# A change to a kernel

A Trainium2 kernel in Tile for eight cores. Each change is traced through the code before it is run; then its result is given, and at the end why.

## The reference

~~~python
import numpy as np
import jax
import jax.numpy as jnp
def _softmax(x, axis=-1):
    return jax.nn.softmax(x, axis=axis)
def _gelu(x):
    return jax.nn.gelu(x, approximate=True)
def _silu(x):
    return jax.nn.silu(x)
def _sigmoid(x):
    return jax.nn.sigmoid(x)
def _layernorm(x, axis=-1, eps=1e-05):
    m = jnp.mean(x, axis=axis, keepdims=True)
    v = jnp.var(x, axis=axis, keepdims=True)
    return (x - m) / jnp.sqrt(v + eps)
def _scatter_add(tgt, idx, src, axis=0):
    return tgt.at[idx].add(src)
def _segment_sum(src, seg, n):
    return jax.ops.segment_sum(src, seg, n)
kernel_name = 'mk_xattn_seq_d1_seqx_r2_40f633'
def setup_float32(seed: int=0):
    np.random.seed(seed)
    _w = jnp.asarray
    def _rec_inputs():
        import jax
        import jax.numpy as jnp
        _rk = jax.random.key(0)
        x = -0.000719 + 1.001 * jax.random.normal(jax.random.fold_in(_rk, 1), (2, 2048, 640), jnp.float32)
        _lenS = 2048 - jax.random.randint(jax.random.fold_in(_rk, 7), (2,), 0, max(1, 2048 // 4) + 1, jnp.int32)
        _lenS2 = 154 - jax.random.randint(jax.random.fold_in(_rk, 8), (2,), 0, max(1, 154 // 4) + 1, jnp.int32)
        _ctx_2048P = jax.random.normal(jax.random.fold_in(_rk, 11), (2, 16, 1024), jnp.float32)
        _ctx_2048c = jax.random.dirichlet(jax.random.fold_in(_rk, 511), 0.3 * jnp.ones((16,), jnp.float32), (2, 154))
        _ctx_2048t = jnp.einsum('bsk,bkd->bsd', _ctx_2048c, _ctx_2048P)
        _ctx_2048t = _ctx_2048t * jax.lax.rsqrt(jnp.mean(jnp.square(_ctx_2048t)) + 1e-12) * 0.953939
        ctx_2048 = 0.00257118 + 0.99863 * (_ctx_2048t + 0.3 * jax.random.normal(jax.random.fold_in(_rk, 611), (2, 154, 1024), jnp.float32))
        fside_S_0 = jax.random.uniform(jax.random.fold_in(_rk, 12), (2048,), jnp.float32, 0.0, 0.999706)
        return (x, ctx_2048, fside_S_0)
    x, ctx_2048, fside_S_0 = _rec_inputs()
    def _L0_xattn_setup():
        import jax, jax.numpy as jnp
        import numpy as np
        HEADS = 20
        NUM_TOKENS = 4
        IP_SCALE = 1.0
        SEM_SCALE = 0.5
        RESCALE = 1.0
        EPS = 1e-12
        def _l2norm(x, axis=-1):
            n = jnp.sqrt(jnp.sum(x * x, axis=axis, keepdims=True))
            return x / jnp.maximum(n, EPS)
        key = jax.random.key(0)
        ks = jax.random.split(key, 10)
        B, S, C = (2, 512, 640)
        T, E = (81, 1024)
        inp = {'hidden_states': jax.random.normal(ks[0], (B, S, C), jnp.float32), 'encoder_hidden_states': jax.random.normal(ks[1], (B, T, E), jnp.float32), 'spatial_mask': jax.random.uniform(ks[2], (S,), jnp.float32), 'W_q': jax.random.normal(ks[3], (C, C), jnp.float32) * C ** (-0.5), 'W_k': jax.random.normal(ks[4], (E, C), jnp.float32) * E ** (-0.5), 'W_v': jax.random.normal(ks[5], (E, C), jnp.float32) * E ** (-0.5), 'W_k_ip': jax.random.normal(ks[6], (E, C), jnp.float32) * E ** (-0.5), 'W_v_ip': jax.random.normal(ks[7], (E, C), jnp.float32) * E ** (-0.5), 'W_out': jax.random.normal(ks[8], (C, C), jnp.float32) * C ** (-0.5), 'b_out': jnp.zeros((C,), jnp.float32)}
        return inp
    _L0_xattn_all = _L0_xattn_setup()
    _L0_xattn_in = {k: v for k, v in _L0_xattn_all.items() if k in ('W_q', 'W_k', 'W_v', 'W_k_ip', 'W_v_ip', 'W_out', 'b_out')}
    del _L0_xattn_all
    return {'x': x, 'ctx_2048': ctx_2048, 'fside_S_0': fside_S_0, 'L0_xattn_W_q': _L0_xattn_in['W_q'], 'L0_xattn_W_k': _L0_xattn_in['W_k'], 'L0_xattn_W_v': _L0_xattn_in['W_v'], 'L0_xattn_W_k_ip': _L0_xattn_in['W_k_ip'], 'L0_xattn_W_v_ip': _L0_xattn_in['W_v_ip'], 'L0_xattn_W_out': _L0_xattn_in['W_out'], 'L0_xattn_b_out': _L0_xattn_in['b_out']}
def reference_float32(x, ctx_2048, fside_S_0, L0_xattn_W_q, L0_xattn_W_k, L0_xattn_W_v, L0_xattn_W_k_ip, L0_xattn_W_v_ip, L0_xattn_W_out, L0_xattn_b_out):
    import jax
    import jax.numpy as jnp
    def _L0_xattn_ref(hidden_states, encoder_hidden_states, spatial_mask, W_q, W_k, W_v, W_k_ip, W_v_ip, W_out, b_out):
        import jax, jax.numpy as jnp
        import numpy as np
        HEADS = 20
        NUM_TOKENS = 4
        IP_SCALE = 1.0
        SEM_SCALE = 0.5
        RESCALE = 1.0
        EPS = 1e-12
        def _l2norm(x, axis=-1):
            n = jnp.sqrt(jnp.sum(x * x, axis=axis, keepdims=True))
            return x / jnp.maximum(n, EPS)
        B, S, C = hidden_states.shape
        H = HEADS
        Dh = C // H
        attn_scale = Dh ** (-0.5)
        residual = hidden_states
        text_ehs = encoder_hidden_states[:, :-NUM_TOKENS]
        ip_ehs = encoder_hidden_states[:, -NUM_TOKENS:]
        def heads(x):
            return x.reshape(B, -1, H, Dh).transpose(0, 2, 1, 3)
        q = heads(hidden_states @ W_q)
        k_t = heads(text_ehs @ W_k)
        v_t = heads(text_ehs @ W_v)
        scores_t = jnp.einsum('bhsd,bhtd->bhst', q, k_t) * attn_scale
        probs_t = jax.nn.softmax(scores_t, axis=-1)
        text_out = jnp.einsum('bhst,bhtd->bhsd', probs_t, v_t)
        text_out = text_out.transpose(0, 2, 1, 3).reshape(B, S, C)
        k_ip = heads(ip_ehs @ W_k_ip)
        v_ip = heads(ip_ehs @ W_v_ip)
        attn_scores = jnp.einsum('bhsd,bhnd->bhsn', q, k_ip) * attn_scale
        qsem = jnp.einsum('bhst,bte->bhse', probs_t, text_ehs)
        qsem = _l2norm(qsem)
        ip_n = _l2norm(ip_ehs)
        sem = jnp.einsum('bhse,bne->bhsn', qsem, ip_n)
        sem = jax.lax.stop_gradient(sem)
        fused = attn_scores + SEM_SCALE * sem
        probs_ip = jax.nn.softmax(fused, axis=-1)
        probs_ip = probs_ip * spatial_mask[None, None, :, None]
        ip_out = jnp.einsum('bhsn,bhnd->bhsd', probs_ip, v_ip)
        ip_out = ip_out.transpose(0, 2, 1, 3).reshape(B, S, C)
        out = text_out + IP_SCALE * ip_out
        out = out @ W_out + b_out
        out = out + residual
        return out / RESCALE
    x = _L0_xattn_ref(x, ctx_2048, fside_S_0, L0_xattn_W_q, L0_xattn_W_k, L0_xattn_W_v, L0_xattn_W_k_ip, L0_xattn_W_v_ip, L0_xattn_W_out, L0_xattn_b_out)
    return x
_drawn_inputs = setup_float32
def setup_float32(seed=0):
    import zlib
    import numpy as np
    out = dict(_drawn_inputs(seed))
    spreads = {'L0_xattn_b_out': (0.0, 0.1)}
    factors = {}
    for name, (base, spread) in spreads.items():
        noise = np.random.default_rng([zlib.crc32(name.encode()), seed]).standard_normal(out[name].shape)
        drawn = base * np.exp(spread * noise) if base else spread * noise
        out[name] = jnp.asarray(drawn.astype(out[name].dtype))
    for name, factor in factors.items():
        out[name] = (out[name] * factor).astype(out[name].dtype)
    return out
def setup_inputs():
    return {k: jnp.asarray(v).astype(jnp.bfloat16) for k, v in setup_float32(0).items()}
def reference(**inputs):
    out = reference_float32(**{k: v.astype(jnp.float32) for k, v in inputs.items()})
    return jax.tree.map(lambda v: v.astype(jnp.bfloat16), out)
~~~

## The kernel

This version passes the check below. Lines that stand in the diff are not repeated here, as marked.

~~~python
from concourse import mybir
import concourse.bass as bass
from concourse.libnrt import PhysicalAddress, get_dma_mask_from_physical, logical_to_physical_core_id
F32 = mybir.dt.float32
BF = mybir.dt.bfloat16
AF = mybir.ActivationFunctionType
ALU = mybir.AluOpType
# ... lines 8 to 13 stand in the diff
def input_shard_spec():
    return {
        "x": ("core_a", QUARTER, None),
        "ctx_2048": ("core_a", None, None),
        "fside_S_0": (QUARTER,),
        "L0_xattn_W_k": (None, QUARTER),
        "L0_xattn_W_v": (None, QUARTER),
        "L0_xattn_W_k_ip": (None, QUARTER),
        "L0_xattn_W_v_ip": (None, QUARTER),
    }
def _phys(arm, rank):
    base = arm.logical - arm.logical % 8
    return logical_to_physical_core_id(base + rank, arm.node_id_4, trn_type="TRN2")
def kernel(tc, ins, outs):
    nc = tc.nc
    out = outs[0]
    x = ins["x"].rearrange("b s c -> (b s) c").rearrange("(p k) c -> p k c", k=4)
    ctx = ins["ctx_2048"].rearrange("b t e -> (b t) e")
    out_t = out.rearrange("b s c -> (b s) c").rearrange("(r p k) c -> p r k c", p=128, k=4)
    with (
        tc.sbuf_pool(name="const", bufs=1) as cp,
        tc.sbuf_pool(name="work", bufs=2) as wp,
        tc.sbuf_pool(name="emp", bufs=7) as ep,
        tc.psum_pool(name="psc", bufs=2) as psc,
        tc.psum_pool(name="pgm", bufs=2) as pgm,
# ... lines 39 to 50 stand in the diff
        xs = ct([128, 4, 640], BF, "xs")
        bias = ct([128, 640], BF, "bias")
# ... lines 53 to 77 stand in the diff
        vipt = ct([128, 480], BF, "vipt")
        gbd = ct([128, 128], BF, "gbd")
# ... lines 80 to 124 stand in the diff
        recv = [ct([128, 8, 640], BF, f"recv{i}") for i in range(4)]
        mine = [ct([128, 640], BF, f"mine{i}") for i in range(4)]
        with tc.collective(replica_groups=GROUPS, shared_outs=[kT[:], vm4[:], vl4[:], *[r[:] for r in recv]], sems=5) as cc:
            for arm in tc.SwitchCoreId([ET.Pool]):
                r = arm.logical % 8
                b, q = r // 4, r % 4
                me = _phys(arm, r)
                taken = 0
                transfers = []
                for q2 in range(4):
                    to = _phys(arm, b * 4 + q2)
                    pa = PhysicalAddress.from_phys(to, node_id=arm.node_id_4)
                    free = get_dma_mask_from_physical(me, to) & ~taken
                    es = [e for e in range(16) if free >> e & 1][:4]
                    assert len(es) == 4
                    m = sum(1 << e for e in es)
                    taken |= m
                    def D(ap):
                        return bass.Dst(ap, rid=pa.rid, pnc=pa.pnc, write_sem=cc.sems[4].sem)
                    transfers.append(bass.RemoteDMATransfer(
                        dma_engine_mask=m,
                        pieces=[([kts[:]], [D(kT[32 * q:32 * q + 32])]),
                                ([vms[:]], [D(vm4[:, q, :])]),
                                ([vls[:]], [D(vl4[32 * q:32 * q + 22, :])])],
# ... lines 149 to 329 stand in the diff
                    root = _phys(arm, 0)
                    masks = [get_dma_mask_from_physical(_phys(arm, q), root) for q in range(8)]
                    if r == 0:
                        nc.sync.dma_start(out=out_t[:, 0, i, :], in_=mine[i][:])
                        cc.wait_inc(cc.sems[i], sum(bin(m).count("1") for m in masks[1:]), acquire=[recv[i][:]])
                        nc.sync.dma_start(out=out_t[:, 1:8, i, :], in_=recv[i][:, 1:8, :])
                    else:
# ... lines 337 to 346 stand in the diff
~~~

## The check

Each version is built for the chip and then run in the instruction-level simulator with its race detector on. The run must end, and the outputs must be finite and agree with the reference within bounds. A version can fail by a data race, a semaphore race, a deadlock, NaN or inf, wrong values, a read of memory that it has not written, or a refusal by the build. The simulator fills memory that was never written with NaN and refuses most reads of bytes that still belong to an earlier tile. Tile gives a tile its slot at its first write; tiles of one tag take their slots in the order in which the code first writes them, while other ready work may be reordered; a deadlock over slots is found when the kernel is built.

## Change 1, to the kernel above

~~~diff
--- before.py
+++ after.py
@@ -8,6 +8,7 @@
 AX = mybir.AxisListType
 ET = mybir.EngineType
 EPS2 = 1e-24
+LNS = 2.0 ** 20
 SCALE = 32 ** -0.5
 GROUPS = [list(range(8))]
 QUARTER = ("core_b", "hbm")
@@ -39,12 +40,13 @@
         tc.psum_pool(name="pgl", bufs=1) as pgl,
         tc.psum_pool(name="pvz", bufs=1) as pvz,
         tc.psum_pool(name="pmi", bufs=1) as pmi,
+        tc.manual_schedule(engines={ET.PE, ET.Activation, ET.DVE, ET.Pool, ET.SP}),
     ):
         def ct(shape, dt, name):
             return cp.tile(shape, dt, name=name)
+        V, A, T, P = nc.vector, nc.scalar, nc.tensor, nc.gpsimd
         ctxm = ct([128, 1024], BF, "ctxm")
         ctxl = ct([26, 1024], BF, "ctxl")
-        ctxip = ct([4, 1024], BF, "ctxip")
         wk, wv, wki, wvi = (ct([128, 8, 160], BF, n) for n in ("wk", "wv", "wki", "wvi"))
         wq = ct([128, 5, 640], BF, "wq")
         wout = ct([128, 5, 640], BF, "wout")
@@ -53,25 +55,22 @@
         mask = ct([128, 4], BF, "mask")
         nc.sync.dma_start(out=ctxm[:], in_=ctx[0:128, :])
         nc.scalar.dma_start(out=ctxl[:], in_=ctx[128:154, :])
-        for t, n, eng in ((wk, "L0_xattn_W_k", nc.sync), (wv, "L0_xattn_W_v", nc.scalar),
-                          (wki, "L0_xattn_W_k_ip", nc.sync), (wvi, "L0_xattn_W_v_ip", nc.scalar)):
-            eng.dma_start(out=t[:], in_=ins[n].rearrange("(p k) c -> p k c", k=8))
-        nc.scalar.dma_start(out=ctxip[:], in_=ctx[150:154, :])
+        for t, n in ((wk, "L0_xattn_W_k"), (wv, "L0_xattn_W_v"), (wki, "L0_xattn_W_k_ip"), (wvi, "L0_xattn_W_v_ip")):
+            nc.sync.dma_start(out=t[:], in_=ins[n].rearrange("(p k) c -> p k c", k=8))
         nc.sync.dma_start(out=xs[:], in_=x)
-        nc.scalar.dma_start(out=wq[:], in_=ins["L0_xattn_W_q"].rearrange("(p k) c -> p k c", k=5))
+        nc.sync.dma_start(out=wq[:], in_=ins["L0_xattn_W_q"].rearrange("(p k) c -> p k c", k=5))
+        nc.sync.dma_start(out=mask[:], in_=ins["fside_S_0"].rearrange("(p k) -> p k", k=4))
         wo = ins["L0_xattn_W_out"].rearrange("(j g d) c -> j d g c", j=4, g=5)
         for j in range(4):
             nc.sync.dma_start(out=wout[32 * j:32 * j + 32], in_=wo[j])
         nc.sync.dma_start(out=bias[:], in_=ins["L0_xattn_b_out"][:].partition_broadcast(128))
-        nc.scalar.dma_start(out=mask[:], in_=ins["fside_S_0"].rearrange("(p k) -> p k", k=4))
+        warm = ct([128, 512], BF, "warm")
+        V.memset(warm[:], 0.0)
         ident = ct([128, 128], BF, "ident")
-        nc.gpsimd.memset(ident[:], 0.0)
-        nc.gpsimd.affine_select(out=ident[:], in_=ident[:], compare_op=ALU.not_equal, fill=1.0,
-                                base=0, pattern=[[-1, 128]], channel_multiplier=1)
-        mhalf = ct([128, 20], F32, "mhalf")
-        nc.gpsimd.memset(mhalf[:], -0.5)
+        P.memset(ident[:], 0.0)
+        P.affine_select(out=ident[:], in_=ident[:], compare_op=ALU.not_equal, fill=1.0,
+                        base=0, pattern=[[-1, 128]], channel_multiplier=1)
         ones = ct([128, 1], BF, "ones")
-        nc.vector.memset(ones[:], 1.0)
         kz = ct([128, 5, 4, 128], BF, "kz")
         kbd = ct([128, 5, 128], BF, "kbd")
         kip = ct([128, 5, 16], BF, "kip")
@@ -80,45 +79,73 @@
         bdv = ct([128, 5, 148], BF, "bdv")
         g2ml = ct([128, 32], BF, "g2ml")
         bdone = ct([128, 4], BF, "bdone")
-        nc.gpsimd.memset(kz[:], 0.0)
-        nc.gpsimd.memset(bdv[:], 0.0)
+        vmm = ct([128, 4, 5, 37], BF, "vmm")
+        V.memset(ones[:], 1.0)
         for t in (kbd, kip, vipt, gbd, g2ml, bdone):
-            nc.vector.memset(t[:], 0.0)
+            V.memset(t[:], 0.0)
         for j in range(4):
-            nc.vector.memset(bdone[32 * j:32 * j + 32, j:j + 1], 1.0)
-        vmm = ct([128, 4, 5, 37], BF, "vmm")
-        nc.gpsimd.memset(vmm[:, :, :, 36:37], 1.0)
+            V.memset(bdone[32 * j:32 * j + 32, j:j + 1], 1.0)
+        P.memset(bdv[:], 0.0)
+        P.memset(vmm[:, :, :, 36:37], 1.0)
+        for j in range(4):
+            P.memset(bdv[32 * j:32 * j + 22, :, 37 * j + 36:37 * j + 37], 1.0)
+        P.memset(kz[:], 0.0)
+        A.preload_act_table_set("natural_log_exp_and_others")
+        pw = psc.tile([128, 512], F32, name="sc")
+        for _ in range(8):
+            T.matmul(pw[:], lhsT=warm[:, 0:128], rhs=warm[:], start=True, stop=True)
         ctxT = ct([128, 8, 154], BF, "ctxT")
         for hf in range(2):
-            pt = psc.tile([128, 4, 154], BF, name="sc")
+            pt = pgm.tile([128, 4, 154], BF, name="gm")
             for k4 in range(4):
                 k = hf * 4 + k4
-                nc.tensor.transpose(pt[:, k4, 0:128], ctxm[:, k::8], ident[:])
-                nc.tensor.transpose(pt[:, k4, 128:154], ctxl[:, k::8], ident[0:26, 0:26])
+                T.transpose(pt[:, k4, 0:128], ctxm[:, k::8], ident[:])
+                T.transpose(pt[:, k4, 128:154], ctxl[:, k::8], ident[0:26, 0:26])
             if hf == 0:
-                nc.vector.tensor_copy(ctxT[:, 0:4, :], pt[:])
+                V.tensor_copy(ctxT[:, 0:4, :], pt[:])
             else:
-                nc.scalar.copy(ctxT[:, 4:8, :], pt[:])
+                A.copy(ctxT[:, 4:8, :], pt[:])
+        junk = ct([26, 1024], BF, "junk")
+        ssq = ct([26, 1], F32, "ssq")
+        A.activation(junk[:], ctxl[:], AF.Square, accum_out=ssq[:])
+        V.tensor_scalar(ssq[:], ssq[:], EPS2, None, ALU.max)
+        rip = ct([26, 1], F32, "rip")
+        A.activation(rip[:], ssq[:], AF.Ln, scale=LNS)
+        A.activation(rip[:], rip[:], AF.Exp, scale=-0.5)
+        rsel = ct([26, 4], BF, "rsel")
+        V.tensor_scalar(rsel[:], ident[0:26, 22:26], rip[:], LNS ** 0.5, ALU.mult, ALU.mult)
+        sel = ct([26, 4, 32], BF, "sel")
+        V.memset(sel[:], 0.0)
+        V.tensor_copy(sel[0:22, :, 0:22], ident[0:22, 0:22].unsqueeze(1).to_broadcast([22, 4, 22]))
         kts = ct([32, 5, 158], BF, "kts")
         vms = ct([128, 160], BF, "vms")
         vls = ct([22, 160], BF, "vls")
-        pk = pgm.tile([128, 158], F32, name="gm")
-        pk5 = pgm.tile([32, 158], F32, name="gm")
+        pk = pvz.tile([128, 158], F32, name="vza")
+        pk5 = pvz.tile([32, 158], F32, name="vzb")
         for dst, c0, c1 in ((pk, 0, 128), (pk5, 128, 160)):
-            for w, lo, hi, t0, t1 in ((wk, 0, 150, 0, 150), (wki, 150, 154, 150, 154), (wvi, 154, 158, 150, 154)):
+            for k in range(8):
+                T.matmul(dst[:, 0:150], lhsT=wk[:, k, c0:c1], rhs=ctxT[:, k, 0:150], start=k == 0, stop=k == 7)
+        pv = psc.tile([128, 160], F32, name="sc")
+        pvl = psc.tile([22, 160], F32, name="sc")
+        for k in range(8):
+            T.matmul(pv[:], lhsT=ctxT[:, k, 0:128], rhs=wv[:, k, :], start=k == 0, stop=k == 7)
+        A.copy(vms[:], pv[:])
+        for k in range(8):
+            T.matmul(pvl[:], lhsT=ctxT[:, k, 128:150], rhs=wv[:, k, :], start=k == 0, stop=k == 7)
+        V.tensor_copy(vls[:], pvl[:])
+        pg = pgm.tile([128, 150], F32, name="gm")
+        for k in range(8):
+            T.matmul(pg[:], lhsT=ctxT[:, k, 0:128], rhs=ctxT[:, k, 0:150], start=k == 0, stop=k == 7)
+        gmm = ct([128, 128], BF, "gmm")
+        A.copy(gmm[:], pg[:, 0:128])
+        A.mul(g2ml[:, 0:22], pg[:, 128:150], 2.0)
+        for w, lo in ((wki, 150), (wvi, 154)):
+            for dst, c0, c1 in ((pk, 0, 128), (pk5, 128, 160)):
                 for k in range(8):
-                    nc.tensor.matmul(dst[:, lo:hi], lhsT=w[:, k, c0:c1], rhs=ctxT[:, k, t0:t1], start=k == 0, stop=k == 7)
+                    T.matmul(dst[:, lo:lo + 4], lhsT=w[:, k, c0:c1], rhs=ctxT[:, k, 150:154], start=k == 0, stop=k == 7)
         for g in range(4):
-            (nc.vector.tensor_copy if g % 2 else nc.scalar.copy)(kts[:, g, :], pk[32 * g:32 * g + 32, :])
-        nc.vector.tensor_copy(kts[:, 4, :], pk5[:])
-        pv = pvz.tile([128, 160], F32, name="vza")
-        pvl = pvz.tile([22, 160], F32, name="vzb")
-        for k in range(8):
-            nc.tensor.matmul(pv[:], lhsT=ctxT[:, k, 0:128], rhs=wv[:, k, :], start=k == 0, stop=k == 7)
-        for k in range(8):
-            nc.tensor.matmul(pvl[:], lhsT=ctxT[:, k, 128:150], rhs=wv[:, k, :], start=k == 0, stop=k == 7)
-        nc.scalar.copy(vms[:], pv[:])
-        nc.vector.tensor_copy(vls[:], pvl[:])
+            (V.tensor_copy if g % 2 else A.copy)(kts[:, g, :], pk[32 * g:32 * g + 32, :])
+        V.tensor_copy(kts[:, 4, :], pk5[:])
         kT = ct([128, 5, 158], BF, "kT")
         vm4 = ct([128, 4, 160], BF, "vm4")
         vl4 = ct([128, 160], BF, "vl4")
@@ -149,181 +176,208 @@
                     ))
                 cc.remote_dma_fused(transfers)
             cc.wait_inc(cc.sems[4], 16, acquire=[kT[:], vm4[:], vl4[:]])
-            gmm = ct([128, 128], BF, "gmm")
-            pg = psc.tile([128, 150], F32, name="sc")
+            pgx = pgm.tile([26, 154], F32, name="gm")
             for k in range(8):
-                nc.tensor.matmul(pg[:], lhsT=ctxT[:, k, 0:128], rhs=ctxT[:, k, 0:150], start=k == 0, stop=k == 7)
-            nc.scalar.copy(gmm[:], pg[:, 0:128])
-            nc.scalar.mul(g2ml[:, 0:22], pg[:, 128:150], 2.0)
-            sq = ct([4, 1024], F32, "sq")
-            ssq = ct([4, 1], F32, "ssq")
-            nc.vector.tensor_tensor(sq[:], ctxip[:], ctxip[:], ALU.mult)
-            nc.vector.tensor_reduce(ssq[:], sq[:], axis=AX.X, op=ALU.add)
-            nc.vector.tensor_scalar(ssq[:], ssq[:], EPS2, None, ALU.max)
-            rip = ct([4, 1], F32, "rip")
-            nc.gpsimd.tensor_tensor(rip[:], ssq[:], mhalf[0:4, 0:1], ALU.pow)
-            pm = psc.tile([4, 150], F32, name="sc")
-            for k in range(8):
-                nc.tensor.matmul(pm[:], lhsT=ctxT[:, k, 150:154], rhs=ctxT[:, k, 0:150], start=k == 0, stop=k == 7)
-            mts = ct([4, 150], BF, "mts")
-            nc.vector.tensor_scalar(mts[:], pm[:], rip[:], None, ALU.mult)
-            pl = psc.tile([22, 26], F32, name="sc")
-            for k in range(8):
-                nc.tensor.matmul(pl[:, 0:22], lhsT=ctxT[:, k, 128:150], rhs=ctxT[:, k, 128:150], start=k == 0, stop=k == 7)
-            nc.tensor.matmul(pl[:, 22:26], lhsT=mts[:, 128:150], rhs=ident[0:4, 0:4], start=True, stop=True)
-            gls = ct([22, 26], BF, "gls")
-            nc.vector.tensor_copy(gls[:], pl[:])
-            sel = ct([22, 4, 32], BF, "sel")
-            nc.vector.tensor_copy(sel[:], ident[0:22, 0:32].unsqueeze(1).to_broadcast([22, 4, 32]))
-            pr = psc.tile([128, 26], F32, name="sc")
-            nc.tensor.matmul(pr[:], lhsT=sel[:].rearrange("p a b -> p (a b)"), rhs=gls[:], start=True, stop=True)
+                T.matmul(pgx[:], lhsT=ctxT[:, k, 128:154], rhs=ctxT[:, k, 0:154], start=k == 0, stop=k == 7)
+            gx = ct([26, 154], BF, "gx")
+            V.tensor_copy(gx[:], pgx[:])
+            xT = ct([128, 5, 512], BF, "xT")
+            def xtr(k):
+                pt = psc.tile([128, 512], BF, name="sc")
+                for st in range(4):
+                    T.transpose(pt[:, st * 128:(st + 1) * 128], xs[:, st, k::5], ident[:])
+                (V.tensor_copy if k % 2 == 0 else A.copy)(xT[:, k, :], pt[:])
+            xtr(0)
+            xtr(1)
+            pmm = pmi.tile([128, 4], F32, name="mi")
+            T.matmul(pmm[:], lhsT=gx[:, 0:128], rhs=rsel[:], start=True, stop=True)
+            V.tensor_copy(vmm[:].rearrange("p a b c -> p (a b) c")[:, :, 32:36], pmm[:].unsqueeze(1).to_broadcast([128, 20, 4]))
+            xtr(2)
+            pl = pmi.tile([22, 4], F32, name="mi")
+            T.matmul(pl[:], lhsT=gx[:, 128:150], rhs=rsel[:], start=True, stop=True)
+            gls = ct([26, 26], BF, "gls")
+            V.memset(gls[:], 0.0)
+            V.tensor_copy(gls[0:22, 0:22], gx[0:22, 128:150])
+            V.tensor_copy(gls[0:22, 22:26], pl[:])
+            xtr(3)
+            xtr(4)
+            pr = pmi.tile([128, 26], F32, name="mi")
+            T.matmul(pr[:], lhsT=sel[:].rearrange("p a b -> p (a b)"), rhs=gls[:], start=True, stop=True)
             for j in range(4):
-                P = slice(32 * j, 32 * j + 32)
-                nc.vector.tensor_copy(gbd[P, 32 * j:32 * j + 22], pr[P, 0:22])
-                nc.vector.tensor_copy(bdv[P, :, 37 * j + 32:37 * j + 36], pr[P, 22:26].unsqueeze(1).to_broadcast([32, 5, 4]))
-                nc.gpsimd.memset(bdv[32 * j:32 * j + 22, :, 37 * j + 36:37 * j + 37], 1.0)
-            pmm = psc.tile([128, 4], F32, name="sc")
-            nc.tensor.matmul(pmm[:], lhsT=mts[:, 0:128], rhs=ident[0:4, 0:4], start=True, stop=True)
-            nc.vector.tensor_copy(vmm[:].rearrange("p a b c -> p (a b) c")[:, :, 32:36], pmm[:].unsqueeze(1).to_broadcast([128, 20, 4]))
+                R = slice(32 * j, 32 * j + 32)
+                V.tensor_copy(gbd[R, 32 * j:32 * j + 22], pr[R, 0:22])
+                V.tensor_copy(bdv[R, :, 37 * j + 32:37 * j + 36], pr[R, 22:26].unsqueeze(1).to_broadcast([32, 5, 4]))
             wqp = ct([128, 5, 5, 128], BF, "wqp")
             for k in range(5):
-                (nc.vector if k % 2 == 0 else nc.gpsimd).tensor_copy(
+                (P if k in (1, 3) else V).tensor_copy(
                     wqp[:, k].rearrange("p g (j d) -> p g j d", d=32),
                     wq[:, k, :].rearrange("p (j g d) -> p g j d", j=4, g=5))
-            xT = ct([128, 5, 512], BF, "xT")
-            for k in range(5):
-                pt = pgm.tile([128, 512], BF, name="gm")
-                for st in range(4):
-                    nc.tensor.transpose(pt[:, st * 128:(st + 1) * 128], xs[:, st, k::5], ident[:])
-                (nc.vector.tensor_copy if k % 2 else nc.scalar.copy)(xT[:, k, :], pt[:])
             qT = ct([128, 5, 512], BF, "qT")
-            for g in range(5):
+            def qproj(g):
                 pq = pgm.tile([128, 512], F32, name="gm")
-                for k in range(5):
-                    nc.tensor.matmul(pq[:], lhsT=wqp[:, k, g, :], rhs=xT[:, k, :], start=k == 0, stop=k == 4)
-                (nc.vector.tensor_copy if g % 2 else nc.scalar.copy)(qT[:, g, :], pq[:])
+                for k in (0, 2, 4, 1, 3):
+                    T.matmul(pq[:], lhsT=wqp[:, k, g, :], rhs=xT[:, k, :], start=k == 0, stop=k == 3)
+                A.copy(qT[:, g, :], pq[:])
+            qproj(0)
+            maskf = ct([128, 4], F32, "maskf")
+            V.tensor_copy(maskf[:], mask[:])
+            P.tensor_copy(vmm[:].rearrange("p a b c -> p (a b) c")[:, :, 0:32],
+                          vm4[:].rearrange("p q c -> p (q c)").rearrange("p (h d) -> p h d", d=32))
+            for j in range(4):
+                R = slice(32 * j, 32 * j + 32)
+                RL = slice(32 * j, 32 * j + 22)
+                V.tensor_copy(kbd[R, :, 32 * j:32 * j + 22], kT[R, :, 128:150])
+                V.tensor_copy(kz[R, :, j, :], kT[R, :, 0:128])
+                P.tensor_copy(bdv[RL, :, 37 * j:37 * j + 32], vl4[RL, :].rearrange("p (g d) -> p g d", d=32))
+            for j in range(4):
+                R = slice(32 * j, 32 * j + 32)
+                V.tensor_copy(kip[R, :, 4 * j:4 * j + 4], kT[R, :, 150:154])
+                V.tensor_copy(vipt[R].rearrange("p (g c) -> p g c", c=96)[:, :, 4 * j:4 * j + 4], kT[R, :, 154:158])
+            for g in range(1, 5):
+                qproj(g)
             xb = ct([128, 4, 640], F32, "xb")
             for st in range(4):
-                nc.gpsimd.tensor_tensor(xb[:, st, :], xs[:, st, :], bias[:], ALU.add)
-            maskf = ct([128, 4], F32, "maskf")
-            nc.gpsimd.tensor_copy(maskf[:], mask[:])
-            for j in range(4):
-                P = slice(32 * j, 32 * j + 32)
-                PL = slice(32 * j, 32 * j + 22)
-                (nc.vector.tensor_copy if j % 2 else nc.scalar.copy)(kz[P, :, j, :], kT[P, :, 0:128])
-                nc.vector.tensor_copy(kbd[P, :, 32 * j:32 * j + 22], kT[P, :, 128:150])
-                nc.vector.tensor_copy(kip[P, :, 4 * j:4 * j + 4], kT[P, :, 150:154])
-                nc.gpsimd.tensor_copy(vipt[P].rearrange("p (g c) -> p g c", c=96)[:, :, 4 * j:4 * j + 4], kT[P, :, 154:158])
-                nc.gpsimd.tensor_copy(bdv[PL, :, 37 * j:37 * j + 32], vl4[PL, :].rearrange("p (g d) -> p g d", d=32))
-            nc.gpsimd.tensor_copy(vmm[:].rearrange("p a b c -> p (a b) c")[:, :, 0:32],
-                                  vm4[:].rearrange("p q c -> p (q c)").rearrange("p (h d) -> p h d", d=32))
+                P.tensor_tensor(xb[:, st, :], xs[:, st, :], bias[:], ALU.add)
             us = ct([80, 640], BF, "us")
-            for hf in range(2):
+            def build_us(hf):
                 C = slice(320 * hf, 320 * hf + 320)
                 pu = pmi.tile([80, 320], F32, name="mi")
                 for g in range(5):
-                    nc.tensor.matmul(pu[:], lhsT=vipt[:, 80 * g:80 * g + 80], rhs=wout[:, g, C], start=g == 0, stop=g == 4)
-                nc.scalar.copy(us[:, C], pu[:])
-            state = {}
-            def main(i):
-                S = slice(128 * i, 128 * i + 128)
-                eL = wp.tile([128, 5, 128], BF, name="eL")
+                    T.matmul(pu[:], lhsT=vipt[:, 80 * g:80 * g + 80], rhs=wout[:, g, C], start=g == 0, stop=g == 4)
+                V.tensor_copy(us[:, C], pu[:])
+            st_ = [dict() for _ in range(4)]
+            rows = lambda i: slice(128 * i, 128 * i + 128)
+            flat = lambda t: t.rearrange("p a b -> p (a b)")
+            def sc_left(i):
+                S = st_[i]
+                S["eL"] = eL = wp.tile([128, 5, 128], BF, name="eL")
                 sc = psc.tile([128, 512], F32, name="sc")
                 for g in range(4):
-                    nc.tensor.matmul(sc[:, 128 * g:128 * g + 128], lhsT=kbd[:, g, :], rhs=qT[:, g, S], start=True, stop=True)
-                nc.scalar.activation(eL[:, 0:4, :].rearrange("p g s -> p (g s)"), sc[:], AF.Exp, scale=SCALE)
+                    T.matmul(sc[:, 128 * g:128 * g + 128], lhsT=kbd[:, g, :], rhs=qT[:, g, rows(i)], start=True, stop=True)
+                A.activation(flat(eL[:, 0:4, :]), sc[:], AF.Exp, scale=SCALE)
                 sc = psc.tile([128, 512], F32, name="sc")
-                nc.tensor.matmul(sc[:, 0:128], lhsT=kbd[:, 4, :], rhs=qT[:, 4, S], start=True, stop=True)
-                nc.scalar.activation(eL[:, 4, :], sc[:, 0:128], AF.Exp, scale=SCALE)
-                vza = pvz.tile([128, 504], F32, name="vza")
-                vzb = pvz.tile([128, 464], F32, name="vzb")
-                gl = pgl.tile([128, 4, 128], F32, name="gl")
-                gl4 = vzb[:, 336:464]
-                nc.tensor.matmul(gl[:].rearrange("p g s -> p (g s)"), lhsT=gbd[:], rhs=eL[:, 0:4, :].rearrange("p g s -> p (g s)"), start=True, stop=False, skip_group_check=True)
-                nc.tensor.matmul(gl4, lhsT=gbd[:], rhs=eL[:, 4, :], start=True, stop=False, skip_group_check=True)
-                prods = []
+                T.matmul(sc[:, 0:128], lhsT=kbd[:, 4, :], rhs=qT[:, 4, rows(i)], start=True, stop=True)
+                A.activation(eL[:, 4, :], sc[:, 0:128], AF.Exp, scale=SCALE)
+            def sc_main(i, g):
+                sc = psc.tile([128, 512], F32, name="sc")
+                for j in range(4):
+                    T.matmul(sc[:, 128 * j:128 * j + 128], lhsT=kz[:, g, j, :], rhs=qT[:, g, rows(i)], start=True, stop=True)
+                st_[i]["em", g] = em = ep.tile([128, 4, 128], BF, name="em")
+                A.activation(flat(em[:]), sc[:], AF.Exp, scale=SCALE)
+            def vz_of(i, g):
+                S = st_[i]
+                return (S["vza"], g) if g < 3 else (S["vzb"], g - 3)
+            def g_main(i, g):
+                S = st_[i]
+                if g == 0:
+                    S["vza"] = pvz.tile([128, 492], F32, name="vza")
+                if g == 3:
+                    S["vzb"] = pvz.tile([128, 476], F32, name="vzb")
+                em = S["em", g]
+                gm = pgm.tile([128, 512], F32, name="gm")
+                T.matmul(gm[:], lhsT=gmm[:], rhs=flat(em[:]), start=True, stop=True)
+                S["pd", g] = pd = ep.tile([128, 4, 128], BF, name="pd")
+                V.tensor_tensor(flat(pd[:]), gm[:], flat(em[:]), ALU.mult)
+                vz, gg = vz_of(i, g)
+                ao = 444 if g < 3 else 296
+                v = vz[:, 148 * gg:148 * gg + 148]
+                T.matmul(v, lhsT=S["eL"][:, g, :], rhs=bdv[:, g, :], start=True, stop=False, skip_group_check=True)
+                for j in range(4):
+                    T.matmul(v[:, 37 * j:37 * j + 37], lhsT=em[:, j, :], rhs=vmm[:, j, g, :], start=False, stop=True, skip_group_check=True)
+                T.matmul(vz[:, ao + 16 * gg:ao + 16 * gg + 16], lhsT=qT[:, g, rows(i)], rhs=kip[:, g, :], start=True, stop=True)
+            def g_left(i, g):
+                S = st_[i]
+                if g == 0:
+                    S["gl"] = pgl.tile([128, 4, 128], F32, name="gl")
+                tgt = S["gl"][:, g, :] if g < 4 else S["vzb"][:, 348:476]
+                for j in range(4):
+                    T.matmul(tgt[32 * j:32 * j + 32, :], lhsT=g2ml[:], rhs=S["em", g][:, j, :], start=True, stop=False, skip_group_check=True)
+            def g_finish(i):
+                S = st_[i]
+                eL = S["eL"]
+                T.matmul(S["vzb"][:, 348:476], lhsT=gbd[:], rhs=eL[:, 4, :], start=False, stop=True, skip_group_check=True)
+                T.matmul(flat(S["gl"][:]), lhsT=gbd[:], rhs=flat(eL[:, 0:4, :]), start=False, stop=True, skip_group_check=True)
+                S["pL"] = pL = wp.tile([128, 5, 128], BF, name="pL")
+                V.tensor_tensor(pL[:, 4, :], S["vzb"][:, 348:476], eL[:, 4, :], ALU.mult)
+                V.tensor_tensor(pL[:, 0:4, :], S["gl"][:], eL[:, 0:4, :], ALU.mult)
+            def s_main(i, g):
+                s4 = st_[i]["vzb"][:, 328 + 4 * g:332 + 4 * g]
+                pd = st_[i]["pd", g]
+                for j in range(4):
+                    T.matmul(s4[:, j:j + 1], lhsT=pd[:, j, :], rhs=ones[:], start=True, stop=False, skip_group_check=True)
+            def s_left(i):
                 for g in range(5):
-                    vz, gg = (vza, g) if g < 3 else (vzb, g - 3)
-                    so, ao = (444, 456) if g < 3 else (296, 304)
-                    sc = psc.tile([128, 512], F32, name="sc")
-                    for j in range(4):
-                        nc.tensor.matmul(sc[:, 128 * j:128 * j + 128], lhsT=kz[:, g, j, :], rhs=qT[:, g, S], start=True, stop=True)
-                    em = ep.tile([128, 4, 128], BF, name="em")
-                    emf = em[:].rearrange("p j s -> p (j s)")
-                    nc.scalar.activation(emf, sc[:], AF.Exp, scale=SCALE)
-                    gm = pgm.tile([128, 512], F32, name="gm")
-                    nc.tensor.matmul(gm[:], lhsT=gmm[:], rhs=emf, start=True, stop=True)
-                    pd = ep.tile([128, 4, 128], BF, name="pd")
-                    nc.vector.tensor_tensor(pd[:].rearrange("p j s -> p (j s)"), gm[:], emf, ALU.mult)
-                    tgt = gl[:, g, :] if g < 4 else gl4
-                    for j in range(4):
-                        nc.tensor.matmul(tgt[32 * j:32 * j + 32, :], lhsT=g2ml[:], rhs=em[:, j, :], start=False, stop=True, skip_group_check=True)
-                    v = vz[:, 148 * gg:148 * gg + 148]
-                    nc.tensor.matmul(v, lhsT=eL[:, g, :], rhs=bdv[:, g, :], start=True, stop=False, skip_group_check=True)
-                    for j in range(4):
-                        nc.tensor.matmul(v[:, 37 * j:37 * j + 37], lhsT=em[:, j, :], rhs=vmm[:, j, g, :], start=False, stop=True, skip_group_check=True)
-                    nc.tensor.matmul(vz[:, ao + 16 * gg:ao + 16 * gg + 16], lhsT=qT[:, g, S], rhs=kip[:, g, :], start=True, stop=True)
-                    prods.append(pd)
-                pL = wp.tile([128, 5, 128], BF, name="pL")
-                nc.vector.tensor_tensor(pL[:, 0:4, :], gl[:], eL[:, 0:4, :], ALU.mult)
-                nc.vector.tensor_tensor(pL[:, 4, :], gl4, eL[:, 4, :], ALU.mult)
+                    s4 = st_[i]["vzb"][:, 328 + 4 * g:332 + 4 * g]
+                    T.matmul(s4, lhsT=st_[i]["pL"][:, g, :], rhs=bdone[:], start=False, stop=True, skip_group_check=True)
+            def norm(i, part):
+                S = st_[i]
+                if part == 0:
+                    S["zr"] = wp.tile([128, 20], F32, name="zr")
+                    S["sn"] = wp.tile([128, 20, 4], F32, name="sn")
+                    S["at"] = wp.tile([128, 20, 32], BF, name="at")
+                    S["asb"] = wp.tile([128, 12, 4], F32, name="asb")
+                vz, h0, nh = ((S["vza"], 0, 12), (S["vzb"], 12, 8))[part]
+                H = slice(h0, h0 + nh)
+                t = vz[:, 0:37 * nh].rearrange("p (h c) -> p h c", c=37)
+                zr = S["zr"]
+                V.reciprocal(zr[:, H], t[:, :, 36])
+                V.tensor_tensor(S["sn"][:, H, :], t[:, :, 32:36], zr[:, H].unsqueeze(2).to_broadcast([128, nh, 4]), ALU.mult)
+                if part == 0:
+                    A.copy(S["asb"][:], vz[:, 444:492].rearrange("p (h n) -> p h n", n=4))
+                V.tensor_tensor(S["at"][:, H, :], t[:, :, 0:32], zr[:, H].unsqueeze(2).to_broadcast([128, nh, 32]), ALU.mult)
+            def tail1(i):
+                S = st_[i]
+                n2 = wp.tile([128, 20], F32, name="n2")
+                zr = S["zr"]
+                V.tensor_tensor(n2[:], S["vzb"][:, 328:348], zr[:], ALU.mult)
+                V.tensor_tensor(n2[:], n2[:], zr[:], ALU.mult)
+                V.tensor_scalar(n2[:], n2[:], EPS2, None, ALU.max)
+                S["rn"] = rn = wp.tile([128, 20], F32, name="rn")
+                A.activation(n2[:], n2[:], AF.Ln, scale=LNS)
+                A.activation(rn[:], n2[:], AF.Exp, scale=-0.5)
+            def tail2(i):
+                S = st_[i]
+                S["f"] = f = wp.tile([128, 20, 4], F32, name="f")
+                K = 2.0 * SCALE * LNS ** -0.5
+                V.tensor_tensor(f[:], S["sn"][:], S["rn"][:].unsqueeze(2).to_broadcast([128, 20, 4]), ALU.mult)
+                V.scalar_tensor_tensor(f[:, 12:20, :], S["vzb"][:, 296:328].rearrange("p (h n) -> p h n", n=4), K, f[:, 12:20, :], ALU.mult, ALU.add)
+                V.scalar_tensor_tensor(f[:, 0:12, :], S["asb"][:], K, f[:, 0:12, :], ALU.mult, ALU.add)
+                mx = wp.tile([128, 20], F32, name="mx")
+                V.tensor_reduce(mx[:], f[:], axis=AX.X, op=ALU.max)
+                V.tensor_tensor(f[:], f[:], mx[:].unsqueeze(2).to_broadcast([128, 20, 4]), ALU.subtract)
+                S["pe"] = pe = wp.tile([128, 20, 4], F32, name="pe")
+                A.activation(pe[:], f[:], AF.Exp, scale=0.5 * LNS ** 0.5)
+            def tail3(i):
+                S = st_[i]
+                sm = wp.tile([128, 20], F32, name="sm")
+                V.tensor_reduce(sm[:], S["pe"][:], axis=AX.X, op=ALU.add)
+                V.reciprocal(sm[:], sm[:])
+                S["pip"] = pip = wp.tile([128, 20, 4], BF, name="pip")
+                V.scalar_tensor_tensor(pip[:], S["pe"][:], maskf[:, i:i + 1], sm[:].unsqueeze(2).to_broadcast([128, 20, 4]), ALU.mult, ALU.mult)
+            def tr(i):
+                S = st_[i]
+                pt = pmi.tile([128, 6, 128], BF, name="mi")
+                atf = flat(S["at"][:])
                 for g in range(5):
-                    vz, gg = (vza, g) if g < 3 else (vzb, g - 3)
-                    so = 444 if g < 3 else 296
-                    s4 = vz[:, so + 4 * gg:so + 4 * gg + 4]
-                    nc.tensor.matmul(s4, lhsT=pL[:, g, :], rhs=bdone[:], start=True, stop=False, skip_group_check=True)
-                    for j in range(4):
-                        nc.tensor.matmul(s4[:, j:j + 1], lhsT=prods[g][:, j, :], rhs=ones[:], start=False, stop=True, skip_group_check=True)
-                state[i] = (vza, vzb)
-            def tail(i):
-                vza, vzb = state.pop(i)
-                zr = wp.tile([128, 20], F32, name="zr")
-                n2 = wp.tile([128, 20], F32, name="n2")
-                sn = wp.tile([128, 20, 4], F32, name="sn")
-                at = wp.tile([128, 20, 32], BF, name="at")
-                for vz, h0, nh, so in ((vza, 0, 12, 444), (vzb, 12, 8, 296)):
-                    H = slice(h0, h0 + nh)
-                    t = vz[:, 0:37 * nh].rearrange("p (h c) -> p h c", c=37)
-                    nc.vector.reciprocal(zr[:, H], t[:, :, 36])
-                    nc.vector.tensor_tensor(at[:, H, :], t[:, :, 0:32], zr[:, H].unsqueeze(2).to_broadcast([128, nh, 32]), ALU.mult)
-                    nc.vector.tensor_tensor(sn[:, H, :], t[:, :, 32:36], zr[:, H].unsqueeze(2).to_broadcast([128, nh, 4]), ALU.mult)
-                    nc.vector.tensor_tensor(n2[:, H], vz[:, so:so + nh], zr[:, H], ALU.mult)
-                nc.gpsimd.tensor_tensor(n2[:], n2[:], zr[:], ALU.mult)
-                nc.gpsimd.tensor_scalar(n2[:], n2[:], EPS2, None, ALU.max)
-                rn = wp.tile([128, 20], F32, name="rn")
-                nc.gpsimd.tensor_tensor(rn[:], n2[:], mhalf[:], ALU.pow)
-                nc.gpsimd.tensor_tensor(sn[:], sn[:], rn[:].unsqueeze(2).to_broadcast([128, 20, 4]), ALU.mult)
-                f = wp.tile([128, 20, 4], F32, name="f")
-                for vz, h0, nh, ao in ((vza, 0, 12, 456), (vzb, 12, 8, 304)):
-                    H = slice(h0, h0 + nh)
-                    nc.vector.scalar_tensor_tensor(f[:, H, :], vz[:, ao:ao + 4 * nh].rearrange("p (h n) -> p h n", n=4), 2.0 * SCALE, sn[:, H, :], ALU.mult, ALU.add)
-                mx = wp.tile([128, 20], F32, name="mx")
-                nc.vector.tensor_reduce(mx[:], f[:], axis=AX.X, op=ALU.max)
-                nc.gpsimd.tensor_tensor(f[:], f[:], mx[:].unsqueeze(2).to_broadcast([128, 20, 4]), ALU.subtract)
-                pe = wp.tile([128, 20, 4], F32, name="pe")
-                nc.scalar.activation(pe[:], f[:], AF.Exp, scale=0.5)
-                sm = wp.tile([128, 20], F32, name="sm")
-                nc.vector.tensor_reduce(sm[:], pe[:], axis=AX.X, op=ALU.add)
-                nc.vector.reciprocal(sm[:], sm[:])
-                nc.gpsimd.tensor_scalar(sm[:], sm[:], maskf[:, i:i + 1], None, ALU.mult)
-                pip = wp.tile([128, 20, 4], BF, name="pip")
-                nc.gpsimd.tensor_tensor(pip[:], pe[:], sm[:].unsqueeze(2).to_broadcast([128, 20, 4]), ALU.mult)
-                pt = pmi.tile([128, 6, 128], BF, name="mi")
-                atf = at[:].rearrange("p h d -> p (h d)")
+                    T.transpose(pt[:, g, :], atf[:, 128 * g:128 * g + 128], ident[:])
+                T.transpose(pt[0:80, 5, :], flat(S["pip"][:]), ident[:])
+                S["aT"] = aT = wp.tile([128, 5, 128], BF, name="aT")
+                S["pT"] = pT = wp.tile([80, 128], BF, name="pT")
+                A.copy(aT[:], pt[:, 0:5, :])
+                A.copy(pT[:], pt[0:80, 5, :])
+            def outproj(i, hf):
+                S = st_[i]
+                C = slice(320 * hf, 320 * hf + 320)
+                po = pmi.tile([128, 320], F32, name="mi")
                 for g in range(5):
-                    nc.tensor.transpose(pt[:, g, :], atf[:, 128 * g:128 * g + 128], ident[:])
-                nc.tensor.transpose(pt[0:80, 5, :], pip[:].rearrange("p h n -> p (h n)"), ident[:])
-                aT = wp.tile([128, 5, 128], BF, name="aT")
-                pT = wp.tile([80, 128], BF, name="pT")
-                nc.scalar.copy(aT[:], pt[:, 0:5, :])
-                nc.scalar.copy(pT[:], pt[0:80, 5, :])
-                for hf in range(2):
-                    C = slice(320 * hf, 320 * hf + 320)
-                    po = pmi.tile([128, 320], F32, name="mi")
-                    for g in range(5):
-                        nc.tensor.matmul(po[:], lhsT=aT[:, g, :], rhs=wout[:, g, C], start=g == 0, stop=False)
-                    nc.tensor.matmul(po[:], lhsT=pT[:], rhs=us[:, C], start=False, stop=True)
-                    nc.vector.tensor_tensor(mine[i][:, C], po[:], xb[:, i, C], ALU.add)
+                    T.matmul(po[:], lhsT=S["aT"][:, g, :], rhs=wout[:, g, C], start=g == 0, stop=False)
+                T.matmul(po[:], lhsT=S["pT"][:], rhs=us[:, C], start=False, stop=True)
+                if i == 3:
+                    V.tensor_tensor(mine[i][:, C], po[:], xb[:, i, C], ALU.add)
+                else:
+                    tmp = wp.tile([128, 320], F32, name="tmp")
+                    A.copy(tmp[:], po[:])
+                    P.tensor_tensor(mine[i][:, C], tmp[:], xb[:, i, C], ALU.add)
             def send(i):
                 for arm in tc.SwitchCoreId([ET.Pool, ET.SP]):
                     r = arm.logical % 8
@@ -337,10 +391,54 @@
                         pa = PhysicalAddress.from_phys(root, node_id=arm.node_id_4)
                         cc.remote_dma(recv[i][:, r, :], mine[i][:], remote_sem=cc.sems[i], pid=pa.pnc,
                                       routing_id=pa.rid, dma_engine_mask=masks[r])
-            main(0)
-            for i in range(1, 4):
-                main(i)
-                tail(i - 1)
-                send(i - 1)
-            tail(3)
+            sc_left(0)
+            sc_main(0, 0)
+            for i in range(4):
+                p = i - 1
+                for g in range(5):
+                    if g < 4:
+                        sc_main(i, g + 1)
+                    elif i < 3:
+                        sc_left(i + 1)
+                        sc_main(i + 1, 0)
+                    g_main(i, g)
+                    if g == 0 and i:
+                        s_main(p, 4)
+                        s_left(p)
+                        norm(p, 1)
+                        tail1(p)
+                    g_left(i, g)
+                    if g >= 1 and g - 1 != 3:
+                        pass
+                    if i:
+                        if g == 1:
+                            tail2(p)
+                        elif g == 2:
+                            tail3(p)
+                            tr(p)
+                        elif g == 3:
+                            outproj(p, 0)
+                        elif g == 4:
+                            outproj(p, 1)
+                    elif g in (1, 2):
+                        build_us(g - 1)
+                    if g == 3:
+                        s_main(i, 0)
+                        s_main(i, 1)
+                        s_main(i, 2)
+                        norm(i, 0)
+                g_finish(i)
+                s_main(i, 3)
+                if i == 3:
+                    s_main(3, 4)
+                    s_left(3)
+                    norm(3, 1)
+                    tail1(3)
+                    tail2(3)
+                    tail3(3)
+                    tr(3)
+                    outproj(3, 0)
+                    outproj(3, 1)
+                if i:
+                    send(p)
             send(3)
~~~

### Trace

1. The diff, hunk by hunk.
 - Constants: `LNS` is added. `tc.manual_schedule(...)` covers PE, Activation, DVE, Pool and SP. `ctxip` is removed.
 - Loads: weights move to `nc.sync`; `warm` is added; `mhalf` is removed.
 - Set-up: memsets change order; `pw` takes a tag `sc` slot; ctx transposes move to tag `gm`; `pk`/`pk5` move to `vza`/`vzb`, and `pv`/`pvl` to `sc`.
 - IP norm: `ctxip` and `pow` give way to rows 22:26 of `ctxl`, `Ln` and `Exp`. `gx`, `rsel`, `gls [26,26]` and `sel [26,4,32]` are new.
 - Main: split into `sc_left`, `sc_main`, `g_main`, `g_left`, `g_finish`, `s_main`, `s_left`, `norm`, `tail1..3`, `tr` and `outproj`. `vza` becomes 492 columns. `vzb` becomes 476: v 0:296, a 296:328, s 328:348, gl4 348:476. The left and main halves of `gl` and `s4` change order.
 - Driver: a hand-written interleave, with `send(p)` at each iteration's end.

2. Can the fixed order close a slot cycle? One bank each: psc 2, pgm 2, pgl 1, pvz 2, pmi 1 = 8. In `vza`, iteration i first writes at `g_main(i,0)`. The previous tile's last reads are `norm(p,0)` at the previous g == 3, earlier in the code. In `vzb`, the first write is at `g_main(i,3)`, and the last reader of the previous tile is `tail2(p)` at g == 1. `gl(i)` is first written after `g_finish(p)`. Every `mi` tile is copied out in the lines directly after its matmuls. `em` and `pd` have 7 slots each; at most pd(p,4) and pd(i,0..3) are held. `eL(i+1)` is written while `eL(i)` lives, and `eL(i-1)` is finished by `g_finish(i-1)`. Every release precedes its new writer in code order, so in-order engines have no cycle.

3. Is every new name written before it is read? `gx` comes from `pgx`. `rsel` takes `ident[0:26, 22:26]`, so ones sit at rows 22..25, which are tokens 150..153 of `ctxl`. `gls` is memset, then columns 0:22 and 22:26 of rows 0:22 are filled. `sel` is memset, then filled. `us` is built at i = 0, g = 1 and 2; its first use is `outproj(0,0)` at i = 1, g = 3. `maskf` and `xb` come before the main loop. `P` is now the Pool engine and slices are named `R`/`RL`, so no slice shadows it.

4. Does the `LNS` algebra hold? `rip` = ssq^-0.5 · LNS^-0.5 and `rsel` multiplies by LNS^0.5. In the tail, `rn` carries LNS^-0.5, `K = 2.0 * SCALE * LNS ** -0.5`, and the final `Exp` has scale 0.5·LNS^0.5. The result is SCALE·attn + 0.5·sem. It agrees.

5. Are new operands legal? Pool touches only SBUF: `tmp` is copied out of PSUM by `A.copy` first, then `P.tensor_tensor` reads `tmp`. `V.tensor_tensor(pL...)` takes one PSUM input and one SBUF input, as does the `pd` product. Widths are at most 512 fp32 columns. The bf16 transposes write even widths (128, 26) at even offsets. No refusal is seen.

6. Written bits in `vza`. In `g_main(i,0)`, v 0:148 is written with start=True, four matmuls with start=False add to 37-column pieces, and then `kip` with start=True writes 444:460. The Trainium skill's PSUM page says a starting matmul clears the written bits of the whole 2 KiB bank over the quadrants it writes, not only of its own columns. The sum for v is complete before the next start, and g = 1 and 2 repeat this. `vza` is sound.

7. Written bits in `gl`: does an earlier half survive until `g_finish`? `g_left` issues `T.matmul(tgt[32 * j:32 * j + 32, :], lhsT=g2ml[:], ..., start=True, stop=False, ...)` for four j.
 - g = 0: each j clears its quadrant and sets columns 0:128.
 - g = 1: each j clears its quadrant's whole bank, columns 0:128 included, and sets 128:256.
 - g = 2 clears again and sets 256:384; g = 3 clears again and sets 384:512.
 Then `T.matmul(flat(S["gl"][:]), lhsT=gbd[:], ..., start=False, ...)` covers 0:512. Bits are set only in 384:512, so only there does it add. Columns 0:384 are overwritten by the `gbd` product, and the 2·G_lm·em term of head groups 0, 1 and 2 is lost. In the earlier order one start covered all 512 columns and the pieces added afterwards.

8. Written bits of gl4 in `vzb`. `g_left(i,4)` starts each quadrant once, after `g_main(i,4)`. Between it and the first line of `g_finish` only `outproj(p,1)` intervenes on PE, in the `mi` bank. The bits are set, and gl4 adds correctly.

9. Written bits of s4 in `vzb`. `s_main` issues `T.matmul(s4[:, j:j + 1], lhsT=pd[:, j, :], rhs=ones[:], start=True, stop=False, ...)`. Each has 128 output partitions, so each clears the bank in all four quadrants. At g == 3, `s_main(i,0)`, `(i,1)` and `(i,2)` make twelve starts. Then `g_main(i,4)` starts v and a in the same bank, `g_left(i,4)` starts gl4, and `s_main(i,3)` and `(i,4)` follow. When `s_left` runs with start=False on 328:348, the only set s column is the last one, 347 (g = 4, j = 3). The other 19 are overwritten by the `pL` product, so the main-token part is dropped.

10. Does `skip_group_check=True` repair this? It skips a check; the flags still reach the hardware. The PSUM page states that such a loss gives wrong numbers and no error, so no crash, NaN or race follows from it.

11. How large is the effect? n2 should be the squared norm over all 150 tokens. For 19 of 20 heads the s column keeps only the part weighted by the 22 left tokens. Groups 0 to 2 keep just G_ll·eL·eL, roughly (22/150)² of the weight product, with a little more from the self terms. `rn` is then several times too large, perhaps six, and the sem term in `f` grows with it. Groups 3 and 4 retain the cross term and inflate by about two. With cosines to the four ip tokens differing by about a tenth, logits shift by a few tenths, ip probabilities change by tens of percent, and the output moves by about 0.05 against values near 1. G_ll is positive semidefinite and `ALU.max` with `EPS2` guards n2, so values stay finite.

12. Does the earlier kernel's behaviour cast doubt? There gl4 was started at the top of `main`, and group 3's v start in the same bank came before its additions at g = 4. By the same rule its `gbd` part was lost for one group, a few percent of n2 for four heads. An error that small fits within bounds, so its pass does not show that a start spares other columns. The bounds themselves are not printed.

13. Remaining places. `norm(i,1)` reads `vzb` 0:296 after `g_main(i,4)`. The `asb` copy is taken before `vza` is reused. `send(p)` follows both `outproj(p, ...)` writes of `mine[p]`. The unchanged semaphore counts in `send` are not disturbed.

14. Weighing: no slot cycle, unwritten read or illegal operand was found. The certain fault on any schedule is the chain of starts in `s_main`, joined by that in `g_left`; both discard earlier partial sums before the start=False matmuls. The remaining uncertainty is whether the bounds tolerate an output shift of about five percent. Forecast: finite but wrong values, from norms that miss the main tokens.

Verdict before the run: it gives wrong values (chance of passing: 33 in 100).

### Result

The version gave wrong values.

~~~text
AssertionError: relative error 4.492521e-02 > 2e-2
assert 0.044925209292725504 < 0.02
~~~

## Trying a fix

Steps 7 and 9: relative error 4.492521e-02 against 2e-2 fits `n2` losing main-token terms to the repeated starts of `g_left` and `s_main`. Only the first start per quadrant of `gl` may stay. In `vzb`, every sum left open must begin after the starts of `g_main(i,4)`.

~~~diff
--- before.py
+++ after.py
@@ -292,5 +292,5 @@
                 tgt = S["gl"][:, g, :] if g < 4 else S["vzb"][:, 348:476]
                 for j in range(4):
-                    T.matmul(tgt[32 * j:32 * j + 32, :], lhsT=g2ml[:], rhs=S["em", g][:, j, :], start=True, stop=False, skip_group_check=True)
+                    T.matmul(tgt[32 * j:32 * j + 32, :], lhsT=g2ml[:], rhs=S["em", g][:, j, :], start=g == 0, stop=False, skip_group_check=True)
             def g_finish(i):
                 S = st_[i]
@@ -305,5 +305,5 @@
                 pd = st_[i]["pd", g]
                 for j in range(4):
-                    T.matmul(s4[:, j:j + 1], lhsT=pd[:, j, :], rhs=ones[:], start=True, stop=False, skip_group_check=True)
+                    T.matmul(s4[:, j:j + 1], lhsT=pd[:, j, :], rhs=ones[:], start=False, stop=False, skip_group_check=True)
             def s_left(i):
                 for g in range(5):
@@ -424,8 +424,8 @@
                         build_us(g - 1)
                     if g == 3:
-                        s_main(i, 0)
-                        s_main(i, 1)
-                        s_main(i, 2)
                         norm(i, 0)
+                s_main(i, 0)
+                s_main(i, 1)
+                s_main(i, 2)
                 g_finish(i)
                 s_main(i, 3)
~~~

The last `kip` start in `vzb` leaves the bits of 328:476 clear, so the first matmul on each s and gl4 column overwrites and the later one adds. In `gl`, g = 0 clears each quadrant's bank once. Moving three `s_main` calls keeps up to five `pd` tiles of an iteration alive, within seven slots. The remaining risks are a group check on matmuls without a start of their own and a second numerical fault hidden so far; both look small. Chance of passing: 87 in 100.

The patched version passed the check.

The pass confirms the patch as a whole: it cures the fault in `gl` and `vzb`, but no hunk was run alone, and the patched version was not run on a chip. "must begin after the starts of `g_main(i,4)`" holds only while those starts stay; without them the early sums could remain. The patch gives up that part of the interleave: `s_main(i, 0)` to `s_main(i, 2)` leave g == 3.

## Why change 1 failed

The deciding rule is the one in the Trainium skill's PSUM page: a start clears written bits over its whole bank and quadrants, and a later matmul without a start overwrites where a bit is clear. Before the change, `gl` had one start over all 512 columns, and each s slice was started and completed before the next start. The page measured this clearing on trn2, so a chip would compute wrong sums too, without an error.

The trace in hindsight. The forecast of wrong values was right, and steps 7 and 9 decided it: the surviving columns are 384:512 of `gl` and column 347 of `vzb`, and both recounts hold. The result settles the doubt left in step 14, whether the bounds tolerate the shift: they do not. Step 11's sizes (`rn` "perhaps six" times too large, output moved by "about 0.05") are estimates; the message supports only the overall size, not the per-head factors. Its "Groups 3 and 4 retain the cross term and inflate by about two" takes in one head too many: the last head of group 4 (j = 3) keeps its main-token part in column 347, as step 9 counts, so its norm is whole. Step 12's claim that the earlier kernel lost the `gbd` part of one group fits its printed order, where gl4's start precedes v's start for group 3, but its "a few percent" is a guess. Step 8 holds for gl4 in the failing version; in the patched version gl4 no longer starts, and the starts of `g_main(i,4)` clear its bits first.

To carry over. When matmuls sharing a PSUM bank and quadrants are split or reordered, list every start in issue order and check that none falls between an accumulation's first write and its last addition, even on other columns. Where that first write carries no start, as in the patch, check also that an earlier start has left the bits of its columns clear.
